# A change to a kernel

A Trainium2 kernel in raw Bass. Each change is traced through the code before it is run; then its result is given, and at the end why.

## The inputs

The reference program's inputs, by name, type and shape:

~~~text
x: float32 [2, 512, 128]
cond_1024: float32 [2, 128]
mask_Bx1x1xS_ff0: float32 [2, 1, 1, 512]
L0_cond_w_q: float32 [128, 128]
L0_cond_b_q: float32 [128]
L0_cond_w_k: float32 [128, 128]
L0_cond_b_k: float32 [128]
L0_cond_w_v: float32 [128, 128]
L0_cond_b_v: float32 [128]
L0_cond_w_o: float32 [128, 128]
L0_cond_b_o: float32 [128]
L0_cond_w_f1: float32 [128, 512]
L0_cond_b_f1: float32 [512]
L0_cond_w_f2: float32 [512, 128]
L0_cond_b_f2: float32 [128]
L0_cond_w_ada: float32 [128, 768]
L0_cond_b_ada: float32 [768]
L0_attn_qkv_w: float32 [192, 128]
L0_attn_qkv_alpha: float32 [192, 1]
L0_attn_bias_q: float32 [1, 16, 1, 1]
L0_attn_bias_k: float32 [1, 16, 1, 1]
L0_attn_q_alpha: float32 [1, 16, 1, 1]
L0_attn_q_zp: float32 [1, 16, 1, 1]
L0_attn_k_alpha: float32 [1, 16, 1, 1]
L0_attn_k_zp: float32 [1, 16, 1, 1]
L0_attn_v_alpha: float32 [1, 16, 1, 1]
L0_attn_v_zp: float32 [1, 16, 1, 1]
L0_attn_attn_alpha: float32 [1, 16, 1, 1]
L0_attn_attn_zp: float32 [1, 16, 1, 1]
L0_attn_proj_w: float32 [128, 64]
L0_attn_proj_b: float32 [128]
L0_attn_proj_alpha: float32 [128, 1]
L0_cond2_c_attn_w: float32 [128, 384]
L0_cond2_c_attn_b: float32 [384]
L0_cond2_c_proj_w: float32 [128, 128]
L0_cond2_c_proj_b: float32 [128]
L0_cond2_uk_w: float32 [128, 128]
L0_cond2_uk_b: float32 [128]
L0_cond2_uv_w: float32 [128, 128]
L0_cond2_uv_b: float32 [128]
L0_ffn_wqkv: float32 [2, 128, 1536]
L0_ffn_q_scale: float32 [2, 64]
L0_ffn_k_scale: float32 [2, 64]
L0_ffn_wo: float32 [2, 512, 128]
L0_ffn_ln_g: float32 [2, 128]
L0_ffn_ln_b: float32 [2, 128]
L0_ffn_w1: float32 [2, 128, 682]
L0_ffn_b1: float32 [2, 682]
L0_ffn_w2: float32 [2, 341, 128]
L0_ffn_b2: float32 [2, 128]
~~~

## The kernel

This version passes the check below. Parts that the changes do not touch are left out, as marked.

~~~python
from contextlib import ExitStack
import numpy as np
import concourse.bass as bass
from concourse import mybir
F32 = mybir.dt.float32
F16 = mybir.dt.float16
BF16 = mybir.dt.bfloat16
U8 = mybir.dt.uint8
U16 = mybir.dt.uint16
ALU = mybir.AluOpType
ACT = mybir.ActivationFunctionType
X = mybir.AxisListType.X
P = 128
B, S, D = 2, 512, 128
TB = S // P
T = B * TB
# ... lines 17 to 24 left out
DH, DHD, WINDOW, DEPTH = 8, 64, 64, 2
# ... lines 26 to 35 left out
VECTORS = [
# ... lines 37 to 41 left out
    ("q_scale", DEPTH * DHD), ("k_scale", DEPTH * DHD), ("ln_g", DEPTH * D), ("ln_b", DEPTH * D),
    ("b2", DEPTH * D),
# ... lines 44 to 49 left out
def build(nc, d, out):
    with ExitStack() as ctx:
# ... lines 52 to 57 left out
        sem = Semaphores()
# ... lines 59 to 63 left out
        ps = ctx.enter_context(nc.psum_tensor("ps", [P, 8, 512], F32))
# ... lines 65 to 82 left out
        uT = sb("uT", [P, T * P])
        wide = {n: sb(n, [P, T, D]) for n in ("x1", "sq", "dev", "u")}
# ... lines 85 to 152 left out
        b1T = sb("b1T", [P, DEPTH, 6])
        CHUNK = (P, P, HID - 2 * P)
        w_d1 = sb("w_d1", [P, DEPTH, 3 * INNER])
        w_do = sb("w_do", [P, DEPTH, INNER // P, D])
        w_h1 = sb("w_h1", [P, DEPTH, 2 * HID])
        w_h2 = sb("w_h2", [P, DEPTH, 3, D])
        ropeL = sb("ropeL", [P, 4, TB, DHD])
        TURN = {n: i for i, n in enumerate(("a", "ao", "m", "b", "bo", "c", "co", "d0", "e0", "d1", "e1"))}
        PROJECTION = {n: i for i, n in enumerate(("a", "ao", "m", "f", "b", "bo", "c", "co"))}
        BLOCK = {"a": 0, "m": 1}
        def projected(p, t):
            return T * PROJECTION[p] + t + 1
# ... lines 165 to 185 left out
        def prob_t(n):
            if n % 6 >= 4:
                return probTC_A[:, n % 6 - 4, :]
            return wide[("sq", "dev", "x1", "u")[n % 6]][:, :, :].rearrange("p t c -> p (t c)")
# ... lines 190 to 221 left out
        def prob_d(U):
            return (wide["sq"], wide["dev"])[U // 2 % 2][:, 4 * (U % 2):4 * (U % 2) + 4, :]
# ... lines 224 to 247 left out
        def _(sp):
# ... lines 249 to 269 left out
            for l in range(DEPTH):
# ... lines 271 to 275 left out
            for b in range(B):
                sp.wait_ge(sem["result"], b + 1)
                load(out[b].rearrange("(t p) c -> p t c", p=P), wide["dev"][:, TB * b:TB * b + TB, :], "stored")
            sp.wait_ge(sem["stored"], 16 * B)
        @block.gpsimd
        def _(pool):
            def step(ins, name="pool_step"):
                pool.wait_ge(sem[name], signal(ins, name))
# ... lines 284 to 297 left out
            def scaled_too(n, src):
                pool.wait_ge(sem["sf"], n + 1)
                for t in range(TB, T):
                    nc.gpsimd.tensor_scalar(wide["sq"][:, t, :], src[:, t, :], sm("xy")[:, t:t + 1], None, ALU.mult)\
# ... lines 302 to 306 left out
            pool.wait_ge(sem["projected"], projected("f", T - 1))
            nc.gpsimd.memset(padq, 0.0).then_inc(sem["pads_clear"], 1)
            scaled_too(1, wide["x1"])
# ... lines 310 to 354 left out
            for l in range(DEPTH):
# ... lines 356 to 364 left out
        def _(act):
# ... lines 366 to 370 left out
            def squares(src, t, out, name):
                nc.scalar.activation(wide["sq"][:, t, :], src[:, t, :], ACT.Square, accum_out=sm(out)[:, t:t + 1])\
                    .then_inc(sem[name], 1)
            def logmap_norm(p, src, source, value):
# ... lines 375 to 381 left out
                if p == "a":
                    act.wait_ge(sem["dev"], n + 1)
                    for t in range(T):
                        squares(wide["dev"], t, "dev2", "dev2")
                act.wait_ge(sem["ratio"], n + 1)
                nc.scalar.activation(sm("ln"), sm("ratio"), ACT.Ln).then_inc(sem["ln"], 1)
                if p == "m":
                    act.wait_ge(sem["dev"], n + 1)
                    for t in range(T):
                        squares(wide["dev"], t, "dev2", "dev2")
                act.wait_ge(sem["var"], n + 1)
                nc.scalar.activation(sm("std"), sm("var"), ACT.Sqrt).then_inc(sem["std"], 1)
                for b in range(B):
                    act.wait_ge(sem["u"], B * n + b + 1)
                    for t in range(TB * b, TB * b + TB):
                        squares(wide["u"], t, "u2", "u2")
# ... lines 398 to 402 left out
            def copy_half(p, half, rows=P):
                act.wait_ge(sem["turned"], 2 * TURN[p] + half + 1)
                nc.scalar.activation(uT[0:rows, half * 512:half * 512 + 512], ps[0:rows, 6 + half, :], ACT.Copy)\
                    .then_inc(sem["turned_copied"], 1)
            def copy_shifted(l, half):
                c = half * 512
                act.wait_ge(sem["turned"], 2 * TURN[f"d{l}"] + half + 1)
                nc.scalar.activation(uT[0:64, c:c + 512], ps[0:64, 6 + half, :], ACT.Copy)
                nc.scalar.activation(uT[64:P, c + 1:c + 512], ps[64:P, 6 + half, 0:511], ACT.Copy)\
# ... lines 412 to 415 left out
            def mobius(p, src, zin, projection):
                n = BLOCK[p]
                for t in range(T):
                    act.wait_ge(sem["taken"], projected(projection, t))
# ... lines 420 to 422 left out
                for b in range(B):
                    act.wait_ge(sem["w"], B * n + b + 1)
                    for t in range(TB * b, TB * b + TB):
                        squares(wide["dev"], t, "dev2", "wsq")
# ... lines 427 to 433 left out
                for t in range(TB):
                    nc.scalar.activation(wide["sq"][:, t, :], src[:, t, :], ACT.Copy, scale=sm("xy")[:, t:t + 1])\
# ... lines 436 to 439 left out
            for t in range(T):
                act.wait_ge(sem["taken"], projected("a", t))
# ... lines 442 to 459 left out
            logmap_norm("m", wide["x1"], "x1", lambda t: t + 1)
            for half in range(2):
                for t in range(TB * half, TB * half + TB):
                    act.wait_ge(sem["taken"], projected("m", t))
                    if t >= 2:
                        act.wait_ge(sem["f2"], t - 1)
                    nc.scalar.activation(wide["sq"][:, 4 * (t % 2):4 * (t % 2) + 4, :].rearrange("p a b -> p (a b)"),
# ... lines 467 to 473 left out
            mobius("m", wide["x1"], zF, "f")
# ... lines 475 to 527 left out
            copy_T("co")
            for l in range(DEPTH):
# ... lines 530 to 608 left out
        def _(dve):
            V = nc.vector
            def step(ins, name="dve_step"):
                dve.wait_ge(sem[name], signal(ins, name))
            def free(ins, name="dve_step"):
                signal(ins, name)
            def taken(t, ins):
                signal(ins, "taken")
                if t % TB == TB - 1:
                    dve.wait_ge(sem["taken"], count["taken"])
# ... lines 619 to 637 left out
            def centre(src):
                total(sm("s1"), src)
                ts(sm("s1"), sm("s1"), 1.0 / D, ALU.mult)
                step(V.tensor_tensor(wide["dev"][:, :, :], src, per_row(sm("s1")), ALU.subtract), "dev")
# ... lines 642 to 664 left out
            def modulate(p, sc, sh):
# ... lines 666 to 668 left out
                u = wide["u"][:, :, :]
                for b in range(B):
                    for t in range(TB * b, TB * b + TB):
                        free(V.scalar_tensor_tensor(out=u[:, t, :], in0=wide["dev"][:, t, :], scalar=sm("std")[:, t:t + 1],
# ... lines 673 to 678 left out
            def mobius(p, src, gate, zin, dst, name):
                dev, sq = wide["dev"][:, :, :], wide["sq"][:, :, :]
# ... lines 681 to 723 left out
            step(V.tensor_copy(ident16[:, :], ident), "constants")
            step(V.tensor_copy(identb[:, :], ident), "constants")
# ... lines 726 to 742 left out
            for t in range(T):
                dve.wait_ge(sem["projected"], projected("a", t))
                taken(t, V.scalar_tensor_tensor(out=z[:, t, :], in0=ps[:, t % 6, 0:3 * D], scalar=sm("us")[:, t:t + 1],
# ... lines 746 to 773 left out
            def quantise_weights(i):
                dve.wait_ge(sem["vec2_in"], 16)
                dve.wait_ge(sem["w2_in"], 16 * 7)
                for w, al, rows, n in (((w_aq, "qkv_alpha", P, 192), (w_ap, "proj_alpha", 64, D))[i],):
                    r = wide["sq"][0:rows, 0:2, :].rearrange("p a b -> p (a b)")[:, 0:n]
# ... lines 779 to 815 left out
            for t in range(T):
                dve.wait_ge(sem["projected"], projected("ao", t))
                taken(t, V.scalar_tensor_tensor(out=z[:, t, 0:D], in0=ps[:, t % 6, 0:D], scalar=1.0 / HEAD_SCALE,
                                                in1=v_("b_o"), op0=ALU.mult, op1=ALU.add))
            mobius("a", x[:, :, :], 2 * D, z[:, :, 0:D], wide["x1"][:, :, :], "x1")
            centre(wide["x1"][:, :, :])
            lengths("m")
            modulate("m", 4 * D, 3 * D)
            for t in range(T):
                dve.wait_ge(sem["projected"], projected("m", t))
                taken(t, V.scalar_tensor_tensor(out=hid1[:, t, :], in0=ps[:, t % 6, :], scalar=sm("us")[:, t:t + 1],
# ... lines 827 to 829 left out
            for t in range(T):
                dve.wait_ge(sem["projected"], projected("f", t))
                taken(t, V.scalar_tensor_tensor(out=zF[:, t, :], in0=ps[:, t % 6, 0:D], scalar=sm("fs")[:, t:t + 1],
                                                in1=v_("b_f2"), op0=ALU.mult, op1=ALU.add))
            mobius("m", wide["x1"][:, :, :], 5 * D, zF, wide["u"][:, :, :], "y")
# ... lines 835 to 856 left out
            for t in range(T):
                dve.wait_ge(sem["projected"], projected("b", t))
                free(V.tensor_copy(z[:, t, 128:192], ps[:, t % 6, 128:192]))
                taken(t, V.tensor_tensor(z[:, t, 0:128].rearrange("p (h e) -> p h e", e=HQ),
# ... lines 861 to 934 left out
            for t in range(T):
                dve.wait_ge(sem["projected"], projected("bo", t))
                taken(t, V.tensor_tensor(x[:, t, :], x[:, t, :], ps[:, t % 6, 0:D], ALU.add))
# ... lines 938 to 940 left out
            for t in range(T):
                dve.wait_ge(sem["projected"], projected("c", t))
                taken(t, V.tensor_tensor(z[:, t, :], ps[:, t % 6, 0:3 * D], v_("c_attn_b"), ALU.add))
# ... lines 944 to 966 left out
            image_scores(0)
            def stage_c(g):
                dve.wait_ge(sem["tC"], g + 1)
                free(V.tensor_copy(staged[:, g % 2, :], ps16[:, 7, 0:1024]), "stagedC")
            stage_c(0)
            for n in range(B * H + 4):
                b, h = divmod(n, H)
                if n < B * H:
                    for i, tiles in enumerate(((3,), (2, 0, 1))):
                        dve.wait_ge(sem["sC"], 2 * n + i + 1)
                        for qt in tiles:
                            bank, col = place(qt)
                            ins = V.tensor_reduce(nmx[:, TB * b + qt, h:h + 1], ps[:, bank, col:col + P * (qt + 1)], X,
                                                  ALU.max, negate=True)
                            if qt == tiles[-1]:
                                step(ins)
                        r = slice(TB * b + min(tiles), TB * b + max(tiles) + 1)
                        free(V.tensor_tensor(nmx[:, r, h], nmx[:, r, h], nsimg[:, r, h], ALU.min), "maxC")
                    if n % 2 == 0 and n + 2 < B * H:
                        stage_c(n // 2 + 1)
                    if n in (2, 3):
                        split(1, n - 2)
                    if n == 4:
                        image_scores(1)
                    if h == H - 1:
                        r = slice(TB * b, TB * b + TB)
                        dve.wait_ge(sem["maxC"], 2 * n + 2)
                        add(simg[:, r, :], simg[:, r, :], nmx[:, r, :], "imx")
                if 1 <= n <= B * H:
                    m = n - 1
                    dve.wait_ge(sem["ptC"], 2 * m + 2)
                    if m == 0:
                        dve.wait_ge(sem["vC"], 1)
                    if m >= 6:
                        dve.wait_ge(sem["pvC"], (m - 6) // 4 + 1)
                    free(V.tensor_copy(prob_v(m), ps[:, 5, 0:256]), "ptC_V")
                if n in (H + 2, B * H + 2):
                    b = n // H - 1
                    r = slice(TB * b, TB * b + TB)
                    dve.wait_ge(sem["eimg"], b + 1)
                    mul(o_tok[:, r, :].rearrange("p t (h e) -> p t h e", e=HD),
                        img[:, b, D:2 * D].rearrange("p (h e) -> p h e", e=HD).unsqueeze(1).to_broadcast([P, TB, H, HD]),
                        eimg[:, r, :].unsqueeze(3).to_broadcast([P, TB, H, HD]))
                g = (n - 6) // 4
                if n >= 6 and (n - 6) % 4 == 0:
                    dve.wait_ge(sem["pvC"], g + 1)
                    free(V.tensor_copy(oT[:, g % 2, :], ps[:, 6, :]), "oT_C")
                if n >= 7 and (n - 7) % 4 == 0:
                    g = (n - 7) // 4
                    dve.wait_ge(sem["toC"], g + 1)
                    step(V.tensor_copy(outC[:, :, 4 * (g % 4):4 * (g % 4) + 4, :],
                                       ps[:, 7, :].rearrange("p (t h e) -> p t h e", t=TB, h=4)[:, :, :, 0:HD + 1]), "oC")
                    if g % 4 == 3:
                        b = g // 4
                        e3 = eimg[:, TB * b:TB * b + TB, :]
                        add(outC[:, :, :, HD], outC[:, :, :, HD], e3)
                        recip(outC[:, :, :, HD], outC[:, :, :, HD])
                        ob = o_tok[:, TB * b:TB * b + TB, :].rearrange("p t (h e) -> p t h e", e=HD)
                        add(ob, ob, outC[:, :, :, 0:HD])
                        mul(ob, ob, outC[:, :, :, HD].unsqueeze(3).to_broadcast([P, TB, H, HD]), "ocn")
            f, h = wide["u"], wide["x1"]
            def send(b):
                step(V.tensor_copy(h[:, TB * b:TB * b + TB, 0:64], f[:, TB * b:TB * b + TB, 0:64]), "f_mid")
            def receive(l, b):
                dve.wait_ge(sem["shift_mm"], B * l + b + 1)
                step(V.tensor_copy(h[:, TB * b:TB * b + TB, 64:D],
                                   shifted_d(b).rearrange("p (t c) -> p t c", t=TB)))
# ... lines 1034 to 1042 stand in the diff
                    for a in range(2):
                        mul(ropeL[:, i + 1, :, 32 * a:32 * a + 32], rope[:, i + 1, :, 32 * a:32 * a + 32],
                            per_tile(s_[:, 32 - 32 * a:64 - 32 * a], TB),
                            name="dve_step")
                def norms(t):
                    dve.wait_ge(sem["d_sq"], T * l + t + 1)
                    free(V.tensor_reduce(sm("dss", 16 * T)[:, 16 * t:16 * t + 16],
                                         sqD[:, t % TB, :].rearrange("p (n c) -> p n c", c=DHD), X, ALU.add), "d_ss")
                def factors(b):
                    dve.wait_ge(sem["d_n"], B * l + b + 1)
                    d_ = dn[:, 64 * b:64 * b + 64]
                    ts(d_, d_, 1e-12, ALU.max)
                    recip(d_, d_)
                    ts(dq8[:, 32 * b:32 * b + 32].rearrange("p (t h) -> p t h", t=TB),
                       d_.rearrange("p (t k h) -> p t k h", t=TB, k=2)[:, :, 0, :], 8.0, ALU.mult, name="d_dn")
                work1 = o_tok[:, :, :].rearrange("p t c -> p (t c)").rearrange("p (t h c) -> p t h c", t=2, h=DH)
                work2 = staged[:, :, :].bitcast(F32).rearrange("p a b -> p (a b)")\
                    .rearrange("p (t h c) -> p t h c", t=2, h=DH)
                def rotate(p, i, r1):
                    q = qkvD[:, 2 * p:2 * p + 2, 512 * i:512 * i + 512].rearrange("p t (h c) -> p t h c", h=DH)
                    def tab(k, a, w):
                        t = 2 * p % TB
                        return ropeL[:, k, t:t + 2, a:a + w].unsqueeze(2).to_broadcast([P, 2, DH, w])
                    step(V.tensor_tensor(r1, q, tab(2 * i, 0, 64), ALU.mult))
                    yield
                    step(V.tensor_tensor(work2[:, :, :, 0:32], q[:, :, :, 32:64], tab(2 * i + 1, 0, 32), ALU.mult))
                    step(V.tensor_tensor(work2[:, :, :, 32:64], q[:, :, :, 0:32], tab(2 * i + 1, 32, 32), ALU.mult))
                    yield
                    step(V.tensor_tensor(r1 if i else q, r1, work2, ALU.add),
                         "ropeQ" if i == 0 else "dve_step")
                    yield
                    if i and p:
                        step(scale_k(V, 2 * p, 2, r1), f"keys{p // 2}")
                        yield
                def at_once(pieces):
                    for _ in pieces:
                        pass
                norms(0)
                dve.wait_ge(sem["d_ev"], T * l + 2)
                at_once(rotate(0, 1, rotated_k(0)))
                for t in range(1, TB):
                    norms(t)
                at_once(rotate(0, 0, work1))
                factors(0)
                step(scale_k(V, 0, 2, rotated_k(0)), "keys0")
                at_once(rotate(1, 1, rotated_k(1)))
                def add_o(t, n, o):
                    dve.wait_ge(sem["do_mm"], T * l + t + n)
                    add(f[:, t:t + n, :], f[:, t:t + n, :], o, "do_ev")
                def less_mean(b):
                    r = slice(TB * b, TB * b + TB)
                    total(sm("s1")[:, r], h[:, r, :])
                    ts(sm("s1")[:, r], sm("s1")[:, r], 1.0 / D, ALU.mult)
                    step(V.tensor_tensor(devL[:, r, :], h[:, r, :], per_row(sm("s1")[:, r]), ALU.subtract), "devD")
                def variance(b):
                    r = slice(TB * b, TB * b + TB)
                    dve.wait_ge(sem["lnsq"], B * l + b + 1)
                    total(sm("var")[:, r], sqL[:, r, :])
                    ts(sm("var")[:, r], sm("var")[:, r], 1.0 / D, ALU.mult, 1e-5, ALU.add, "lnvar")
                def normalise(b):
                    r = slice(TB * b, TB * b + TB)
                    dev = devL[:, r, :]
                    dve.wait_ge(sem["lnstd"], B * l + b + 1)
                    recip(sm("std")[:, r], sm("std")[:, r])
                    for t in range(TB * b, TB * b + TB):
                        free(V.scalar_tensor_tensor(out=devL[:, t, :], in0=devL[:, t, :], scalar=sm("std")[:, t:t + 1],
# ... lines 1109 to 1115 left out
                    for p in (2, 3):
                        yield from rotate(p, 1, work1)
                        yield from rotate(p, 0, work1)
                rest = later_rotations()
                next(rest)
                next(rest)
                for u in range(UNITS + 1):
                    U = UNITS * l + u
                    if u < UNITS:
                        dve.wait_ge(sem["sD"], U + 1)
                        c = 4 * (U % 4)
                        if U >= 4:
                            dve.wait_ge(sem["expD"], 4 * (U - 3))
                        nm, nb = (sm(n, 16)[:, c:c + 4].rearrange("p (j a) -> p j a", j=2) for n in ("nmD", "nbD"))
                        step(V.tensor_reduce(nm, scores_d(u), X, ALU.max, negate=True))
                        if u == 11:
                            add_o(0, 2, ps[:, 6:8, 256:256 + P])
                        if u in (12, 13):
                            add_o(u - 10, 1, projected_o(u - 10).unsqueeze(1))
                        if u == 14:
                            receive(l, 0)
                        hh = 8 * (u // 2) + 4 * (u % 2)
                        free(V.tensor_tensor(nb, nm, dq8[:, hh:hh + 4].rearrange("p (a j) -> p j a", j=2), ALU.mult),
                             "maxD")
                        if u == 13:
                            send(0)
                    next(rest, None)
                    if u == 0:
                        factors(1)
                    if u >= 1:
                        dve.wait_ge(sem["expD"], 4 * U)
                        c = 4 * ((U - 1) % 4)
                        if U >= 5:
                            dve.wait_ge(sem["normD"], U - 4)
                        free(V.reciprocal(sm("rsD", 16)[:, c:c + 4], sm("sumD", 16)[:, c:c + 4]), "ratesD")
                    next(rest, None)
                    if u >= 13 and u % 2:
                        put_o(l, (u - 5) // 2)
                    if u == 14:
                        less_mean(0)
                variance(0)
                put_o(l, T - 2)
                def gated(b, c):
                    q = 3 * (B * l + b) + c
                    w = CHUNK[c]
                    dve.wait_ge(sem["gelu"], q + 1)
                    free(V.scalar_tensor_tensor(out=hidTD[0:w, c, 512 * b:512 * b + 512], in0=ps[0:w, 3 - 2 * (c % 2), :],
                                                scalar=b1T[0:w, l, c:c + 1], in1=gateT[0:w, q % 2, :],
                                                op0=ALU.add, op1=ALU.mult), "hg")
                def finish(b):
                    r = slice(TB * b, TB * b + TB)
                    dve.wait_ge(sem["g_mm"], B * l + b + 1)
                    step(V.tensor_tensor(f[:, r, :], f[:, r, :], ps[:, 5 - b, :].rearrange("p (t c) -> p t c", t=TB),
                                         ALU.add), "g_ev")
                    add(f[:, r, :], f[:, r, :], per_tile(v_("b2")[:, l * D:(l + 1) * D], TB), "f_ready")
                    if l + 1 == DEPTH:
                        add(wide["dev"][:, r, :], f[:, r, :], x[:, r, :], "result")
                normalise(0)
                put_o(l, T - 1)
                add_o(TB, TB, ps[:, 0, :].rearrange("p (t c) -> p t c", t=TB))
                send(1)
                gated(0, 0)
                receive(l, 1)
                less_mean(1)
                gated(0, 1)
                variance(1)
# ... lines 1182 to 1189 stand in the diff
            M = nc.tensor.matmul
            def transposes(p, src, rows=P, tiles=range(T)):
                for t in tiles:
                    ins = nc.tensor.transpose(ps[0:rows, 6 + t // 4, (t % 4) * P:(t % 4) * P + P], src(t), ident)
                    if t % 4 == 3:
                        ins.then_inc(sem["turned"], 1)
            def project(p, lhs, rhs, n, chunks=1):
                for t in range(T):
                    if t % 4 == 0 and p != "f":
                        pe.wait_ge(sem["turned_copied"], 2 * TURN[p] + t // 4 + 1)
                    if t >= 6:
                        pe.wait_ge(sem["taken"], projected(p, t - 6))
                    for c in range(chunks):
                        ins = M(ps[:, t % 6, 0:n], lhs(t, c), rhs(c), start=(c == 0), stop=(c == chunks - 1))
                    ins.then_inc(sem["projected"], 1)
            def keep_busy(n):
                for _ in range(n):
                    M(ps[:, 5, :], ones16[:, :], ones16[:, 0:1].to_broadcast([P, 512]), start=True, stop=True)
            def tile_T(t, c=0):
                return uT[:, t * P:(t + 1) * P]
            pe.wait_ge(sem["ones16"], 1)
            keep_busy(30)
            pe.wait_ge(sem["cst_in"], 16)
            for b in range(B):
                pe.wait_ge(sem["cond_b"], b + 1)
                M(ps[:, 2 * b, :], cond_b[:, b, :], w_ada[:, 0:512], start=True, stop=True)
                M(ps[:, 2 * b + 1, 0:256], cond_b[:, b, :], w_ada[:, 512:768], start=True, stop=True)\
                    .then_inc(sem["adaP"], 1)
            keep_busy(8)
            for b in range(B):
                pe.wait_ge(sem["u"], b + 1)
                transposes("a", lambda t: wide["u"][:, t, :], tiles=range(TB * b, TB * b + TB))
            pe.wait_ge(sem["w_in"], 64)
            project("a", tile_T, lambda c: w_qkv[:, :], 3 * D)
            pe.wait_ge(sem["hnA"], 2)
            keep_busy(8)
            pe.wait_ge(sem["hfA"], 1)
            keep_busy(8)
            pe.wait_ge(sem["lowA"], 1)
            keep_busy(4)
            def parts_a(b):
                pe.wait_ge(sem["lowA"], 2 * (b + 1))
                pe.wait_ge(sem[f"twiceA{b}"], 4)
            def group_T(G, bank, padq, padk, cols, name, id16, view):
                b, g = divmod(G, cols)
                for i, pad in enumerate((padq, padk)):
                    for tt in range(TB):
                        ins = nc.tensor.transpose(view[:, bank, i * 512 + tt * P:i * 512 + tt * P + P],
                                                  pad[:, TB * b + tt, g * P:(g + 1) * P], id16)
                ins.then_inc(sem[name], 1)
            def st_a(n):
                G, kt = divmod(n, TB)
                pe.wait_ge(sem["stagedA"], G + 1)
                for j in range(4):
                    if n >= 1 and j % 2 == 0:
                        pe.wait_ge(sem["expA"], 2 * (n - 1) + j // 2 + 1)
                    k = staged[32 * j:32 * j + 32, G % 2, 512 + kt * P:512 + kt * P + P]
                    ins = M(ps[:, j, :], k, staged[32 * j:32 * j + 32, G % 2, 0:512], start=True, stop=True)
                    if j % 2 == 1:
                        ins.then_inc(sem["stA"], 1)
            def pv_a(n):
                G, kt = divmod(n, TB)
                b, g = divmod(G, 4)
                pe.wait_ge(sem["expA"], 2 * n + 2)
                if n == 0:
                    pe.wait_ge(sem["vA_ones"], 1)
# ... lines 1256 to 1297 left out
            for b in range(B):
                pe.wait_ge(sem["u"], B + b + 1)
                transposes("m", lambda t: wide["u"][:, t, :], tiles=range(TB * b, TB * b + TB))
            project("m", tile_T, lambda c: w_f1[:, :], FF)
            for g in range(8):
                pe.wait_ge(sem["taken"], projected("m", TB * (g // 4) + TB - 1))
# ... lines 1304 to 1314 left out
            transposes("b", lambda t: wide["u"][:, t, :])
# ... lines 1316 to 1318 left out
            pe.wait_ge(sem["taken"], projected("b", 5))
# ... lines 1320 to 1388 left out
            project("bo", lambda t, c: uT[0:64, t * P:(t + 1) * P], lambda c: w_ap[:, :], D)
            for b in range(B):
                pe.wait_ge(sem["taken"], projected("bo", TB * b + TB - 1))
                transposes("c", lambda t: x[:, t, :], tiles=range(TB * b, TB * b + TB))
# ... lines 1393 to 1405 left out
                    if n >= 1 and qt:
                        pe.wait_ge(sem["expC"], 4 * (n - 1) + read)
                    bank, col = place(qt)
                    w = P * (qt + 1)
                    o = ps[:, bank, col:col + w]
                    M(o, stb[r, G % 2, qt * P:qt * P + P], stb[r, G % 2, 512:512 + w], start=(qt > 0), stop=False)
                for qt in (3, 2, 0, 1)[parts]:
                    bank, col = place(qt)
                    ins = M(ps[:, bank, col + P * qt:col + P * qt + P], identb[:, :], cmask[:, :], start=False, stop=(qt != 2))
                ins.then_inc(sem["sC"], 1)
            def t_c(n):
                pe.wait_ge(sem["expC"], 4 * n + 4)
                if n >= 1:
                    pe.wait_ge(sem["ptC_A"], n)
                    pe.wait_ge(sem["ptC_V"], n)
                for kt in (0, 1, 3, 2):
                    bank, col = place(3 - kt)
                    for qt in range(kt, TB):
                        c = col + (qt - kt) * P
                        a = at(qt) + kt * P
                        ins = nc.tensor.transpose(ps[:, 3 + bank, c:c + P], probC[:, n % 2, a:a + P], ident)
                    if kt in (3, 2):
                        ins.then_inc(sem["ptC"], 1)
            def pv_c(g):
                b = 4 * g // H
                if g % (H // 4) == 0:
                    pe.wait_ge(sem["vC"], b + 1)
                pe.wait_ge(sem["ptC_A"], 4 * g + 4)
                pe.wait_ge(sem["ptC_V"], 4 * g + 4)
                if g:
                    pe.wait_ge(sem["oT_C"], g)
                for kt in range(TB):
                    for j in range(4):
                        n = 4 * g + j
                        a = at(3 - kt)
                        pt = prob_t(n)
                        if a >= 1024:
                            pt, a = prob_v(n), a - 1024
                        ins = M(ps[32 * j:32 * j + 32, 6, P * kt:512], vC[:, TB * b + kt, n % H, :],
                                pt[:, a:a + 512 - P * kt], start=(kt == 0), stop=(kt == TB - 1))
                ins.then_inc(sem["pvC"], 1)
            group_T(0, 7, padqC, padkC, 8, "tC", identb[:, :], psb16)
            s_c(0, slice(0, 1))
            for n in range(B * H + 4):
                if n < B * H:
                    s_c(n, slice(1, 4))
                    if n % 2 == 0 and n + 2 < B * H:
                        if n >= 8 and n % 4 == 0:
                            pe.wait_ge(sem["oC"], (n - 4) // 4)
                        if n // 2 + 1 == H // 2:
                            parts_c(1)
                        group_T(n // 2 + 1, 7, padqC, padkC, 8, "tC", identb[:, :], psb16)
                if 1 <= n <= B * H:
                    t_c(n - 1)
                if n + 1 < B * H:
                    s_c(n + 1, slice(0, 1))
                if n >= 7 and (n - 7) % 4 == 0:
                    g = (n - 7) // 4
                    pe.wait_ge(sem["oT_C"], g + 1)
                    if n // 2 + 1 <= B * H // 2:
                        pe.wait_ge(sem["stagedC"], n // 2 + 1)
                    turn_back(7, oT[:, g % 2, :], "toC")
                if n >= 5 and n % 4 == 1:
                    pv_c((n - 5) // 4)
            pe.wait_ge(sem["ocn"], B)
            transposes("co", lambda t: o_tok[:, t, :])
# ... lines 1472 to 1488 stand in the diff
                            pe.wait_ge(sem["taken"], projected("co", T - 1))
                    if t >= 2:
                        pe.wait_ge(sem["d_ev"], T * l + t - 1)
                    for i in range(3):
                        ins = M(ps[:, 3 * (t % 2) + i, :], tile_T(t), w_d1[:, l, 512 * i:512 * i + 512], start=True, stop=True)
                    ins.then_inc(sem["d_mm"], 1)
                def turn_piece(p, i, s):
                    if i < 2:
                        pe.wait_ge(sem[f"keys{p // 2}"], 2 * l + p % 2 + 1)
                    else:
                        pe.wait_ge(sem["ropeQ"], T // 2 * l + p + 1)
                    for k in range(2):
                        for tt in range(2):
                            c = 512 * (1 - i // 2) + P * (2 * (i % 2) + k)
                            ins = nc.tensor.transpose(spare_d(s)[:, k, P * tt:P * tt + P], qkvD[:, 2 * p + tt, c:c + P], ident)
                    ins.then_inc(sem["qkT_D"], 1)
                def project_o(t, o):
                    pe.wait_ge(sem[f"o_D{t // TB}"], TB * l + t % TB + 1)
                    for c in range(4):
                        ins = M(o, oTD[:, c, t * P:(t + 1) * P],
                                w_do[:, l, c, :], start=(c == 0), stop=(c == 3))
                    ins.then_inc(sem["do_mm"], 1)
                def shift_rows(b):
                    pe.wait_ge(sem["f_mid"], B * l + b + 1)
                    t0 = TB * b
                    f = wide["u"]
                    M(shifted_d(b), next_row, f[:, t0:t0 + TB, 64:D], start=True, stop=False)
                    M(shifted_d(b)[:, 64:256], next_tile, f[:, t0:t0 + TB - 1, 64:D], start=False, stop=True)\
                        .then_inc(sem["shift_mm"], 1)
                def s_d(u):
                    t = u // 2
                    m = P * (u % (2 * TB) < 2)
                    for j in range(2):
                        M(ps[:, 6 * (u % 2) + j, 0:256], identb[:, :], dmask[:, m:m + P].unsqueeze(1).to_broadcast([P, 2, P]),
                          start=True, stop=False)
                    for a in range(2):
                        for half in range(2):
                            for j in range(2):
                                r, pair = slice(64 * j, 64 * j + 64), 2 * (u % 2) + a
                                q = qTD[r, pair, t * P + WINDOW * half:t * P + WINDOW * half + WINDOW]
                                o = scores_d(u)[WINDOW * half:WINDOW * half + WINDOW, j, a, :]
                                k = kTD[r, pair, t * P:t * P + P]
                                if half == 0:
                                    if t % TB:
                                        M(o[:, WINDOW:P], q, kTD[r, pair, t * P - WINDOW:t * P], start=False, stop=False)
                                    o, k = o[:, 0:WINDOW], k[:, 0:WINDOW]
                                ins = M(o, q, k, start=False, stop=(a == 1))
                    ins.then_inc(sem["sD"], 1)
                def turn_e(b):
                    pe.wait_ge(sem["lnD"], B * l + b + 1)
                    transposes(f"e{l}", lambda t: devL[:, t, :], tiles=range(TB * b, TB * b + TB))
                def pv_d(t, v):
                    for half in range(2):
                        rows = slice(0, WINDOW if half == 0 and t % TB == 0 else P)
                        for a in range(2):
                            for j in range(2):
                                pair, c = 2 * (v % 2) + a, P * (2 * j + a) + WINDOW * half
                                values = 2 * INNER * half + DHD * (2 * pair + j)
                                o = P * pair + WINDOW * half
                                ins = M(ps[64 * j:64 * j + 64, 4 + t % 2, o:o + WINDOW], qkvD[rows, t, values:values + DHD],
                                        probTD[rows, v % 2, c:c + WINDOW], start=True, stop=True)
                    ins.then_inc(sem["pvD"], 1)
                pe.wait_ge(sem["turned_copied"], 2 * TURN[f"d{l}"] + 2)
                for k, (p, i) in enumerate(FIRST_PIECES):
                    if k == 1:
                        pe.wait_ge(sem["d_ev"], T * l + T - 1)
                    if k >= 2:
                        pe.wait_ge(sem["qk_ev"], UNITS * l + k - 1)
                    turn_piece(p, i, 1 - k % 2)
                pe.wait_ge(sem["d_ev"], T * (l + 1))
                for u in range(UNITS + 3):
                    U = UNITS * l + u
                    if u < UNITS:
                        if u >= 2:
                            pe.wait_ge(sem["expD"], 4 * (U - 1))
                        pe.wait_ge(sem["qk_ev"], UNITS * l + min(u + 4, UNITS))
                        if u + 5 < UNITS:
                            turn_piece((u + 5) // PIECES, (u + 5) % PIECES, u % 2)
                        for t in PROJECTED_AT.get(u, ()):
                            project_o(t, projected_o(t))
                        if u >= 13:
                            pe.wait_ge(sem["do_ev"], 4 * l + u - 12)
                        if u == 14:
                            shift_rows(0)
                        s_d(u)
                        if u == 0:
                            keep_busy(8)
                    if 2 <= u < UNITS + 2:
                        pe.wait_ge(sem["normD"], U - 1)
                        if U >= 4:
                            pe.wait_ge(sem["ptcD"], U - 3)
                        for k in range(4):
                            ins = nc.tensor.transpose(ps[:, 2 + u % 2, P * k:P * k + P], prob_d(U - 2)[:, k, :], ident)
                        ins.then_inc(sem["ptD"], 1)
                    if u >= 3:
                        t = (u - 3) // 2
                        b = t // TB
                        pe.wait_ge(sem["ptcD"], U - 2)
                        pe.wait_ge(sem["mixD"], 2 * (T * l + t) - (B * l + b) + 1)
                        if u % 2 and T * l + t >= 2:
                            before = T * l + t - 2
                            pe.wait_ge(sem[f"o_D{before % T // TB}"], TB * (before // T) + before % TB + 1)
                        pv_d(t, u - 3)
                    if u > UNITS:
                        if u == UNITS + 1:
                            pe.wait_ge(sem["expD"], 4 * (U - 2))
                        else:
                            turn_e(0)
                        for t in range(2 * u - 2 * UNITS + 2, 2 * u - 2 * UNITS + 4):
                            project_o(t, ps[:, 0, P * (t - TB):P * (t - TB) + P])
                def hidden(b, c):
                    q = 3 * (B * l + b) + c
                    w = CHUNK[c]
                    pe.wait_ge(sem["turned_copied"], 2 * TURN[f"e{l}"] + b + 1)
                    if c == 1:
                        pe.wait_ge(sem["do_ev"], 4 * (l + 1))
                    if q >= 2:
                        pe.wait_ge(sem["hg"], q - 1)
                    for a in (1, 0):
                        ins = M(ps[0:w, 3 - 2 * (c % 2) - a, :], w_h1[:, l, HID * a + P * c:HID * a + P * c + w],
                                uT[:, 512 * b:512 * b + 512], start=True, stop=True)
                    ins.then_inc(sem["e_mm"], 1)
                def down(b):
                    pe.wait_ge(sem["hg"], 3 * (B * l + b + 1))
                    for tt in range(TB):
                        for c in range(3):
                            w = CHUNK[c]
                            ins = M(ps[:, 5 - b, tt * P:tt * P + P], hidTD[0:w, c, 512 * b + tt * P:512 * b + tt * P + P],
                                    w_h2[0:w, l, c, :], start=(c == 0), stop=(c == 2))
                    ins.then_inc(sem["g_mm"], 1)
                hidden(0, 0)
                shift_rows(1)
                hidden(0, 1)
                hidden(0, 2)
                down(0)
# ... lines 1624 to 1629 stand in the diff
    half = np.arange(0, DHD, 2, dtype=f)
    inv = (f(1.0) / (f(10000.0) ** (half / f(DHD)))).astype(f)
    t = np.arange(S, dtype=f)
    freqs = (t[:, None] * inv[None, :]).astype(f)
    base = ((half + f(0.4 * DHD)) / f(1.4 * DHD)).astype(f)
    power = ((t - f(S // 2)) / f(WINDOW // 2)).astype(f)
    scale = (base[None, :] ** power[:, None]).astype(f)
    cos, sin = np.cos(freqs), np.sin(freqs)
    def both(a, b):
        return np.concatenate([a, b], axis=1).astype(f)
    return np.stack([both(cos * scale, cos * scale), both(-sin * scale, sin * scale),
                     both(cos / scale, cos / scale), both(-sin / scale, sin / scale)])
def masks():
    i = np.arange(P)[:, None]
    causal = np.where(np.arange(P)[None, :] > i, NEG_C, 0.0)
    j = np.arange(P)[None, :]
    out_of_reach = np.where(i // WINDOW == j // WINDOW, j > i, j % WINDOW < i % WINDOW)
    band = np.where(np.concatenate([out_of_reach, out_of_reach | ((i < WINDOW) & (j >= WINDOW))], axis=1), NEG_D, 0.0)
    last_to_first = np.zeros((P, P))
    last_to_first[P - 1, 0] = 1.0
    return np.concatenate([np.eye(P), causal, band, np.eye(P, k=1), last_to_first], axis=1).astype(np.float32)
def lay_out(i):
    a = {k: np.asarray(v) for k, v in i.items()}
    c, q, e, f = "L0_cond_", "L0_attn_", "L0_cond2_", "L0_ffn_"
    parts = {
        "b_ada": a[c + "b_ada"], "b_qkv": np.concatenate([a[c + "b_q"], a[c + "b_k"], a[c + "b_v"]]),
        "b_o": a[c + "b_o"], "b_f1": a[c + "b_f1"], "b_f2": a[c + "b_f2"],
        "c_attn_b": a[e + "c_attn_b"], "c_proj_b": a[e + "c_proj_b"], "uk_b": a[e + "uk_b"], "uv_b": a[e + "uv_b"],
    }
    for n in ("qkv_alpha", "proj_alpha", "proj_b", "bias_q", "bias_k", "q_alpha", "k_alpha", "v_alpha", "q_zp", "k_zp",
              "v_zp", "attn_alpha", "attn_zp"):
        parts[n] = a[q + n]
    for n in ("q_scale", "k_scale", "ln_g", "ln_b", "b2"):
        parts[n] = a[f + n]
    return {
        "x": a["x"], "condT": a["cond_1024"].T, "maskT": a["mask_Bx1x1xS_ff0"].reshape(T, P).T,
        "vec": np.concatenate([parts[n].reshape(-1) for n, _ in VECTORS])[None, :],
        "cst": masks(), "rope": rope_tables(),
        "w_ada": a[c + "w_ada"], "w_qkv": np.concatenate([a[c + "w_q"], a[c + "w_k"], a[c + "w_v"]], axis=1),
        "w_o": a[c + "w_o"], "w_f1": a[c + "w_f1"], "w_f2": a[c + "w_f2"],
        "w_aqT": a[q + "qkv_w"].T, "w_apT": a[q + "proj_w"].T, "w_ca": a[e + "c_attn_w"], "w_cp": a[e + "c_proj_w"],
        "w_imgT": np.concatenate([a[e + "uk_w"].T, a[e + "uv_w"].T], axis=1),
        "b1T": np.pad(a[f + "b1"].reshape(DEPTH, 2, HID), ((0, 0), (0, 0), (0, 3 * P - HID)))
               .reshape(DEPTH, 6, P).transpose(2, 0, 1),
        "wqkv": a[f + "wqkv"], "wo": a[f + "wo"], "w1": a[f + "w1"], "w2": a[f + "w2"],
    }
def kernel(**inputs):
    import concourse.bacc as bacc
    from concourse.bass_utils import run_bass_kernel_spmd
    arrays = {"in_" + n: np.ascontiguousarray(a) for n, a in lay_out(inputs).items()}
    nc = bacc.Bacc("TRN2", target_bir_lowering=False, num_devices=1)
    d = {n[3:]: nc.dram_tensor(n, a.shape, F32, kind="ExternalInput").ap() for n, a in arrays.items()}
    out = nc.dram_tensor("out", (B, S, D), F32, kind="ExternalOutput").ap()
    build(nc, d, out)
    return run_bass_kernel_spmd(nc, [arrays], core_ids=[0]).results[0]["out"]
~~~

## The check

Each version is built for the chip and then run in the instruction-level simulator with its race detector on. The run must end, and the outputs must be finite and agree with the reference within bounds. A version can fail by a data race, a semaphore race, a deadlock, NaN or inf, wrong values, a read of memory that it has not written, or a refusal by the build. The simulator fills memory that was never written with NaN and refuses most reads of bytes that still belong to an earlier tile.

## Change 1, to the kernel above

~~~diff
--- before.py
+++ after.py
@@ -1034,9 +1034,13 @@
             for t in range(T):
                 dve.wait_ge(sem["projected"], projected("co", t))
                 taken(t, V.tensor_tensor(wide["u"][:, t, :], ps[:, t % 6, 0:D], v_("c_proj_b"), ALU.add))
+            def no_row_before(b):
+                step(V.memset(uT[64:P, 512 * b:512 * b + 1], 0.0), "constants")
             dn, dq8 = sm("dn", 16 * T), sm("dq8", 8 * T)
             for l in range(DEPTH):
-                step(V.memset(uT[64:P, 0:T * P:512], 0.0), "constants")
+                if l == 0:
+                    for b in range(B):
+                        no_row_before(b)
                 for i, name in ((0, "q_scale"), (2, "k_scale")):
                     s_ = v_(name)[:, l * DHD:(l + 1) * DHD]
                     mul(ropeL[:, i], rope[:, i], per_tile(s_, TB))
@@ -1182,8 +1186,12 @@
                 gated(0, 2)
                 normalise(1)
                 finish(0)
+                if l + 1 < DEPTH:
+                    no_row_before(0)
                 for c in range(3):
                     gated(1, c)
+                if l + 1 < DEPTH:
+                    no_row_before(1)
                 finish(1)
         @block.tensor
         def _(pe):
@@ -1472,17 +1480,18 @@
             project("co", tile_T, lambda c: w_cp[:, :], D)
             pe.wait_ge(sem["w3_in"], 16 * 5 * DEPTH + 16)
             pe.wait_ge(sem["dmask"], 1)
+            def turn_d(l, b):
+                if l:
+                    pe.wait_ge(sem["f_ready"], B * (l - 1) + b + 1)
+                else:
+                    pe.wait_ge(sem["taken"], projected("co", TB * b + TB - 1))
+                transposes(f"d{l}", lambda t: wide["u"][:, t, :], tiles=range(TB * b, TB * b + TB))
             for l in range(DEPTH):
                 for t in range(T):
-                    if t in (0, 2):
-                        b = t // 2
-                        if l:
-                            pe.wait_ge(sem["f_ready"], B * (l - 1) + b + 1)
-                        else:
-                            pe.wait_ge(sem["taken"], projected("co", TB * b + TB - 1))
-                        transposes(f"d{l}", lambda t: wide["u"][:, t, :], tiles=range(TB * b, TB * b + TB))
-                    if t == 0:
-                        pe.wait_ge(sem["constants"], l + 3)
+                    if t == 2 or t == 0 and l == 0:
+                        turn_d(l, t // 2)
+                    if t % TB == 0:
+                        pe.wait_ge(sem["constants"], 2 + B * l + t // TB + 1)
                     if t % TB == 0:
                         pe.wait_ge(sem["turned_copied"], 2 * TURN[f"d{l}"] + t // TB + 1)
                         if l == 0:
@@ -1624,6 +1633,8 @@
                 turn_e(1)
                 for c in range(3):
                     hidden(1, c)
+                if l + 1 < DEPTH:
+                    turn_d(l + 1, 0)
                 down(1)
 def rope_tables():
     f = np.float32
~~~

### Trace

1. What each hunk alters.
 - DVE, before the layer loop: adds `no_row_before(b)`, a memset of `uT[64:P, 512*b:512*b+1]` that steps `constants`. The strided memset of columns 0 and 512 in every layer becomes two memsets at l=0 only.
 - DVE, layer tail: `no_row_before(0)` after `finish(0)` and `no_row_before(1)` after the three `gated(1, c)`, if a layer follows.
 - PE, projection loop: `turn_d(l, b)` holds the transposes of `wide["u"]` into bank 6+b with their `f_ready`/`taken` waits. The loop issues it at t=2, and at t=0 only for l=0. The wait `constants >= l+3` at t=0 becomes `2 + B*l + t//TB + 1` at t=0 and t=4.
 - PE, layer tail: `turn_d(l+1, 0)` between `hidden(1, 2)` and `down(1)`.

2. Do the `constants` counts agree? Two `tensor_copy` steps, ident16 and identb, give 2, which agrees with the old first wait of 3. At l=0 the memsets make 3 and 4, and PE waits 3 at t=0 and 4 at t=4. The layer-0 tail makes 5 and 6, and at l=1 PE waits 5 and 6. The last layer adds none and nothing waits for more. All the printed increments are on DVE, and each is followed by its own wait, so the value is monotone and unambiguous.

3. Are the memsets legal, and do they hit live bytes? The operand is a [64, 1] fp32 SBUF slice starting at partition 64.
 - At l=0 the loop just above has waited `projected("co", t)` for all eight t, so the reads of `uT` by `project("co", ...)` are finished.
 - `no_row_before(0)` in the tail writes column 0, which `hidden(0, c)` reads through `uT[:, 0:512]`. `finish(0)` waited `g_mm >= 1`, and `down(0)` comes after the three `hidden(0, c)` on PE, where matmuls complete in program order. The reads are done.
 - `no_row_before(1)` writes column 512, read by `hidden(1, c)`. `gated(1, 2)` waits `gelu >= 6`; the ACT lines raising `gelu` are left out, but that product needs the matmul signalled by `e_mm`.
 - `copy_shifted` writes `uT[64:P, c + 1:c + 512]`, which excludes column c, so memset and copy are disjoint in either order.

4. Can early `turn_d(1, 0)` deadlock? It waits `f_ready >= 1`, raised by `finish(0)` at l=0. That needs `g_mm >= 1` from `down(0)`, already issued. Before it, `hidden(1, 2)` has q=5 and waits `hg >= 4`, that is `gated(1, 0)`, which needs `gelu >= 4` from `hidden(1, 0)`. `down(1)` waits `hg >= 6` from `gated(1, 2)`, and that chain contains no wait on the new transposes. No cycle appears in the printed lines.

5. Is bank 6 free for `turn_d(1, 0)`? It holds the e0 transposes of half 0 until ACT copies them. `hidden(0, 0)` waited `turned_copied >= 2*8 + 1 = 17`, so that copy is over. Where `shifted_d(1)` lies is left out, but its reader `receive(0, 1)` steps on DVE before `finish(0)`, hence before `f_ready` 1. Later DVE reads in the layer use banks 3, 1, 3 and 4. The order on `turned` stays e0 half 0 (17), e0 half 1 (18), d1 half 0 (19), as `copy_shifted(1, 0)` expects with 2*9 + 1.

6. Are the source bytes stable? `turn_d(1, 0)` reads `wide["u"]` tiles 0 to 3 after `f_ready` 1. `finish(1)` writes tiles 4 to 7. The next printed write of tiles 0 to 3 is `add_o(0, 2, ...)` at l=1, u=11, behind `do_mm` from later PE work. The overlap with `finish(1)` is therefore disjoint.

7. Which waits went away at l=1, t=0? The old `constants >= 4` was met by the memset at the head of DVE's layer 1, after `finish(1)` of layer 0. It also held PE until DVE had finished all its layer-0 PSUM reads. The new wait, `constants >= 5`, is met by `no_row_before(0)`, ahead of `gated(1, 0)`. Every bank the projection then overwrites needs another closing line.
 - t=0 writes banks 0, 1, 2. `gated(1, 1)` reads bank 1, and the gate matmuls sit in banks 2 and 0. `down(1)` made PE wait `hg >= 6`, so these reads are done. Closed.
 - t=1 writes `ps[:, 3 * (1 % 2) + i, :]`, banks 3, 4, 5. Bank 3 is read by `gated(1, 0)` and `gated(1, 2)`: closed by `hg >= 6`. Bank 5 is read by `finish(0)`: closed by the `f_ready >= 1` wait in `turn_d(1, 0)`.
 - Bank 4: `down(1)` writes `ps[:, 5 - b, ...]` with b=1, bank 4, and raises `g_mm` to 2. `finish(1)` then reads all of `ps[:, 4, :]` on DVE and signals `g_ev`. What holds the t=1 matmul with i=1 until that read ends?

8. The PE waits between `down(1)` and that matmul, in order:
 - t=0: `turn_d` is skipped, since l=1.
 - `constants >= 5`: already met before `gated(1, 0)`.
 - `turned_copied >= 19`: ACT's `copy_shifted(1, 0)`, which itself waits `turned >= 19`, raised before `down(1)`.
 - The `taken` wait applies to l=0 only. `d_ev` applies only for t >= 2.
 - t=1: neither 2 nor a multiple of 4, so no wait at all.

 `f_ready >= 2`, which would cover `finish(1)`, is first waited in `turn_d(1, 1)` at t=2, one tile too late. PE never waits on `g_ev` in its printed layer loop.

9. Could ACT supply the order indirectly? Its layer body is left out. The printed `copy_shifted` carries only the `turned` wait, and nothing printed makes ACT wait on `finish(1)`. The DVE wait on `g_mm` orders the read after `down(1)` but says nothing to PE.

10. How tight is it? After the last matmul of `down(1)`, PE issues three 512-column products, bank 3, then bank 4 with `start=True`. Meanwhile DVE must receive `g_mm` and stream 512 fp32 columns out of bank 4. A slow PE may often land later, but no semaphore expresses that. The Trainium skill's PSUM page says a TensorE write and a VectorE read in one bank and quadrant at once raise `PSUM_COLLISION`, with no hardware arbitration; a semaphore guard by bank is required.

11. The finding in step 8 is the only open one. The `constants` counts, the memsets, bank 6 and the progress of the queues close. The overwrite of bank 4 at l=1, t=1 is unordered with the read in `finish(1)` of layer 0, whatever the timing, so a race detector should report it before any value is compared. The remaining doubt is a possible order in ACT's unseen lines. The forecast is a data race.

Verdict before the run: it fails with a data race (chance of passing: 11 in 100).

### Result

The version failed with a data race.

~~~text
PsumBankConflict: PSUM bank conflict (core 0): DVE READ(ps) and the earlier PE WRITE(ps) both use PSUM bank 4, partitions 0-31, and nothing orders them: the earlier instruction is PE instruction #3093 and engine DVE is only synchronized with PE instructions through #3088.
Prior Instruction I-8832 :  PE Matmult out=[dt.float32@ps_set+2048:[[4096, 128], [1, 512]]] in=[dt.float32@w_d1_set+2048:[[3072, 128], [1, 512]], dt.float32@uT_set+128:[[1024, 128], [1, 128]]] start_tensor_calc=True stop_tensor_calc=True tile_size=(128, 128) tile_position=(0, 0) 
Current Instruction I-4308 : DVE TensorTensor wait:S[g_mm]>=2 out=[dt.float32@u_set+512:[[1024, 128], [1, 512]]] in=[dt.float32@u_set+512:[[1024, 128], [1, 512]], dt.float32@ps_set+2048:[[4096, 128], [1, 512]]] op=AluOpType.add  update:S[g_ev]++1
~~~

## Trying a fix

Steps 7 and 8 found this fault. The Matmult reads `uT` from 128 and `w_d1` from 2048 = 1536 + 512: l=1, t=1, i=1, bank 4. The TensorTensor, with `g_mm` >= 2 and `u` from 512, is `finish(1)` of layer 0. PE needs its `g_ev`.

~~~diff
--- before.py
+++ after.py
@@ -1489,4 +1489,6 @@
             for l in range(DEPTH):
                 for t in range(T):
+                    if l and t == 1:
+                        pe.wait_ge(sem["g_ev"], B * l)
                     if t == 2 or t == 0 and l == 0:
                         turn_d(l, t // 2)
~~~

Each `finish` steps `g_ev` once, so B * l = 2 at l=1 is the signal of the bank 4 read that must end. `finish(1)` needs only `down(1)`, already issued on PE, so no cycle arises. Later increments follow DVE's own waits. Tile 0 and both early `turn_d` parts of the change stay. The risks are a left-out user of `g_ev` and a second fault in ACT's unseen evacuation. Chance of passing: 88 in 100.

The patched version passed the check.

The pass bears out that the `g_ev` wait closes the reported race in the simulator; the patched version was not run on a chip. It cures the fault and keeps the change, although "both early `turn_d` parts" is wrong: only `turn_d(1, 0)` moved ahead of `down(1)`. The bank 3 matmul of t=1 waits too, which it does not need; the wait could stand just before i=1. No hunk was tested alone.

## Why change 1 failed

The rule that decides the case is the race detector's, and the Trainium skill's PSUM page agrees: accesses by two engines to one bank and quadrant need a semaphore between them. In the passing kernel `constants` >= `l+3` protected bank 4, because DVE raised it by its layer-1 memset, after `finish(1)`. On a chip a collision error or sums overwritten through `start=True` could follow, depending on timing; this was not run.

The trace in hindsight. Steps 7 and 8 decided it: they found the bank, the unguarded matmul and the late `f_ready` wait, and they hold. The counts in steps 2, 4, 5 and 8 were recounted and hold as well. Steps 3 and 9 rested partly on left-out ACT lines, and step 5 left the place of `shifted_d(1)` open. The message settles step 9: no indirect order reached bank 4. The patched version's pass, with only the `g_ev` wait added, settles in the simulator the doubts over the memsets, bank 6 and deadlock.

To carry over. When a wait is moved earlier or weakened to start PE work sooner, list every PSUM bank that the following matmuls overwrite and find, for each, what orders them after the last read or write of it by another engine. A wait kept for a constant may also have been the only guard of a bank.
